# A change to a kernel

A Trainium2 kernel in raw Bass. Each change is traced through the code before it is run; then its result is given, and at the end why.

## The inputs

From the reference program:

~~~python
kernel_name = 'mk_adaln_attn_ffn_d1_seqx_r8_65ba74'
~~~

The reference program's inputs, by name, type and shape:

~~~text
x: float32 [4, 256, 256]
fside_BxSxS_0: float32 [4, 256, 256]
cond_512: float32 [4, 64]
L0_cond_w: float32 [256]
L0_cond_u: float32 [256]
L0_attn_Wq: float32 [256, 2048]
L0_attn_Wk: float32 [256, 512]
L0_attn_Wv: float32 [256, 512]
L0_attn_Wg: float32 [2048, 4]
L0_attn_Wd: float32 [512, 4]
L0_attn_Wo: float32 [2048, 256]
L0_cond2_w: float32 [256]
L0_cond2_u: float32 [256]
L0_ffn_gate_weight: float32 [64, 256]
L0_ffn_gate_up_weights: float32 [64, 256, 192]
L0_ffn_down_weights: float32 [64, 96, 256]
~~~

## The kernel

This version passes the check below. Parts that the changes do not touch are left out, as marked.

~~~python
from contextlib import ExitStack
import numpy as np
import concourse.bass as bass
from concourse import mybir
ALU = mybir.AluOpType
ACT = mybir.ActivationFunctionType
AX = mybir.AxisListType
F32 = mybir.dt.float32
F32R = mybir.dt.float32r
P = 128
KIB = 1024
BIG = float(2.0 ** 100)
# ... lines 13 to 17 left out
def adaln_attn_ffn(nc, x, side, cond, w1, u1, Wq, Wk, Wv, Wg, Wd, Wo, w2, u2, gate_w, gate_up, down, out):
    NB, T, C = x.shape
# ... lines 20 to 22 left out
    NTB = NT // P
    KV = Wg.shape[1]
    HD = P
    H = Wq.shape[1] // HD
    G = H // KV
    NE, _, I2 = gate_up.shape
    I = I2 // 2
    TD = cond.shape[1]
    TOPK = 8
    SCALE = float(HD) ** -0.5
    NU = NB * KV
# ... lines 34 to 40 left out
    empty_d = nc.dram_tensor("empty_rows", [NB, KV, T], F32, kind="Internal").ap()
    comb_d = nc.dram_tensor("combine_rows", [NE, NT], F32, kind="Internal").ap()
    with ExitStack() as ctx:
# ... lines 44 to 48 left out
        def sem(name):
            return ctx.enter_context(nc.semaphore(name))
# ... lines 51 to 73 left out
        wu = tiny("wu", [P, 8])
# ... lines 75 to 89 left out
        ekv = at("ekv", [P, CC, T], take(2 * KIB))
# ... lines 91 to 94 left out
        nb_ = at("nbk", [P, CC, T + 8], take(CC * (T + 8) * 4))
# ... lines 96 to 100 left out
        wqh = at("wqh", [P, CC, H * HD], take(16 * KIB), F32R)
        wql = at("wql", [P, CC, H * HD], take(16 * KIB), F32R)
# ... lines 103 to 128 left out
        wq_raw = at("wq_raw", [P, CC, H * HD], r1)
        pth = [at(f"pth{i}", [P, BANK], r1 + 4 * KIB * i, F32R) for i in range(3)]
        ptl = [at(f"ptl{i}", [P, BANK], r1 + 4 * KIB * i + 2 * KIB, F32R) for i in range(3)]
        emp = [at(f"emp{i}", [P, KV, P], r1 + 12 * KIB + 2 * KIB * i, F32R) for i in range(2)]
        side_tm = at("side_tm", [P, NTB, C], r3)
        x_tm = at("x_tm", [P, NTB, C], r3 + 8 * KIB)
# ... lines 135 to 137 left out
        gw_rows = at("gw_rows", [NE, C], row_off)
# ... lines 139 to 142 left out
        cond_b = at("cond_b", [P, NB * TD], k0)
# ... lines 144 to 172 left out
        combT = at("combT", [NE, NT], take(4 * KIB))
        rmx = at("rmx", [P, NTB], take(32))
        rtop = at("rtop", [P, NTB, TOPK], take(256))
        rs8 = at("rs8", [P, NTB], take(32))
# ... lines 177 to 184 stand in the diff
        turned_act = sem("turned_act")
        tf_sum = sem("tf_sum")
        tf_ready = sem("tf_ready")
        dec_ready = sem("dec_ready")
        wkv_hi, wkv_lo = sem("wkv_hi"), sem("wkv_lo")
        wq_hi, wq_lo = sem("wq_hi"), sem("wq_lo")
        dve_seq = sem("dve_seq")
        act_seq = sem("act_seq")
        cond_in = sem("cond_in")
        cond_exp = sem("cond_exp")
        cond_uv = sem("cond_uv")
        cond_scan = sem("cond_scan")
        cond_sum = sem("cond_sum")
        h_full, h_hi, h_lo = sem("h_full"), sem("h_hi"), sem("h_lo")
        proj_done, proj_hi, proj_lo = sem("proj_done"), sem("proj_hi"), sem("proj_lo")
        gate_exp = sem("gate_exp")
        bias_ready = sem("bias_ready")
# ... lines 202 to 207 stand in the diff
        ot_done, ot_copied = sem("ot_done"), sem("ot_copied")
        out_done, x_added = sem("out_done"), sem("x_added")
        gu_loaded = [sem("gu_loaded0"), sem("gu_loaded1")]
        w_hi, w_lo = sem("w_hi"), sem("w_lo")
        sig2_ready, h2_full, h2_hi, h2_lo = sem("sig2_ready"), sem("h2_full"), sem("h2_hi"), sem("h2_lo")
        rt_logits, rt_shift, rt_exp, rt_comb, rt_turned, rt_copied, rt_stored = (
            sem(n) for n in ("rt_logits", "rt_shift", "rt_exp", "rt_comb", "rt_turned", "rt_copied", "rt_stored"))
        wb_loaded = [sem(f"wb_loaded{j}") for j in range(FK)]
        u_ready = sem("u_ready")
        gu_done, silu_done, a_ready, a_hi, a_lo, dn_done = (
            sem(n) for n in ("gu_done", "silu_done", "a_ready", "a_hi", "a_lo", "dn_done"))
        y_ready, y_turned, y_copied, stored = (sem(n) for n in ("y_ready", "y_turned", "y_copied", "stored"))
        def round_projs(u):
            b, n = divmod(u, KV)
            r = [("Q", u + 2, i) for i in range(2)] if u + 2 < NU else []
# ... lines 223 to 255 stand in the diff
            d = sum(s[0] in by_dve for s in startup[:k])
            return d, k - d
        block = ctx.enter_context(nc.Block())
# ... lines 259 to 279 stand in the diff
                sp.dma_start(bias_d[b].rearrange("n (t p) -> (n t) p", p=P), brow[:]).then_inc(rows_stored, 16)
                sp.wait_ge(empty_ready, b + 1)
                sp.dma_start(empty_d[b].rearrange("n (t p) -> (n t) p", p=P), erow[:]).then_inc(rows_stored, 16)
                sp.wait_ge(rows_stored, 32 * (b + 1))
                if b >= 2:
                    sp.wait_ge(logits, 3 * KV * (b - 1))
# ... lines 286 to 296 stand in the diff
            def load_wb(g, first=False):
                for j in range(FK):
                    if not first:
                        sp.wait_ge(a_ready, g * STEPS - STEPS + 2 * j + 2)
                    e0, r0 = divmod(j * P, I)
                    n0 = I - r0
                    for e, p0, p1 in ((e0, 0, n0), (e0 + 1, n0, P)):
                        sp.dma_start(wb[j][p0:p1, :], comb_d[bass.ds(g * EG + e, 1), :].to_broadcast([p1 - p0, NT])).then_inc(wb_loaded[j], 16)
# ... lines 305 to 319 left out
            for i in range(4):
                sp.wait_ge(y_copied, i + 1)
                sp.dma_start(tm(out, 0)[:, 0:2, :] if i == 0 else out.rearrange("b (j p) c -> p (b j) c", p=P)[:, 2 * i:2 * i + 2, :],
# ... lines 323 to 325 left out
        def _(pool):
# ... lines 327 to 330 left out
            def f32(a):
                return a.bitcast(F32)
            def cond_products(job):
                n = job_no[job]
                b = job[1]
                pool.wait_ge(cond_exp, n + 1)
                nc.gpsimd.tensor_tensor(eukv[:], euk[:], vT[:, :, b * T:(b + 1) * T], ALU.mult).then_inc(cond_uv, 1)
            def cond_sums(job):
                n = job_no[job]
                pool.wait_ge(cond_scan, n + 1)
                pool.wait_ge(cond_uv, n + 1)
# ... lines 342 to 348 stand in the diff
            def normalise(u):
                pool.wait_ge(recips, u + 1)
                for lg, c in ((lg0, 0), (lg1, 1)):
                    t = lg[u % 2]
# ... lines 353 to 379 stand in the diff
                for j in range(CC):
                    pool.wait_ge(w_hi, g * 3 + (j + 1))
                    src = gu_raw[par][:, :, j, :].rearrange("p e (s i) -> p s e i", s=2)
                    hi = f32(guh[par][:, j]).rearrange("p s (e i) -> p s e i", e=EG)
                    lo = gul[par][:, j].rearrange("p s (e i) -> p s e i", e=EG)
                    for s in range(2):
                        ins = nc.gpsimd.tensor_tensor(lo[:, s], src[:, s], hi[:, s], ALU.subtract)
                    ins.then_inc(w_lo, 1)
                pool.wait_ge(w_hi, g * 3 + 3)
                nc.gpsimd.tensor_tensor(dnl[par][:], dn_raw[par][:], f32(dnh[par][:]), ALU.subtract).then_inc(w_lo, 1)
# ... lines 390 to 395 left out
        def _(act):
# ... lines 397 to 403 left out
            copy = lambda o_, i_, s=1.0: nc.scalar.activation(o_, i_, ACT.Copy, scale=s)
            def empty_startup(k):
                what, a, c = startup[k]
                act.wait_ge(turned, k + 1)
                p = bank_of(k)
                if what == "x":
                    s_ = slice(a * BANK, (a + 1) * BANK)
                    act.wait_ge(turned, k + 1)
                    copy(xT[:, c, s_], p)
                    return nc.scalar.activation(sig[:, c, s_], p, ACT.Sigmoid)
                if what == "gw":
                    return copy(gwT[:], p[:, 0:CC * NE].rearrange("p (c e) -> p c e", c=CC))
                if what == "wq":
                    return copy(wT[:, 2 * a:2 * a + 2, :], p.rearrange("p (m c) -> p m c", m=2))
                if what == "wv":
                    return copy(wvT[:, 2 * a:2 * a + 2, :], p.rearrange("p (m c) -> p m c", m=2))
                return copy(wgd[:], p[:, 0:CC * 2 * KV].rearrange("p (c e) -> p c e", c=CC))
            def proj_hi_part(j):
                kind, i, h = j
                k = order[j]
                act.wait_ge(proj_done, k + 1)
                p = ps[:, k % 2, :]
                if kind == "Q":
                    if i == 0 and h == 0:
                        act.wait_ge(wkv_lo, 2)
                    copy(qh[:, 2 * h:2 * h + 2, :], p.rearrange("p (m t) -> p m t", m=2), -SCALE).then_inc(proj_hi, 1)
                elif kind == "K":
                    if i == 1 and h == 0:
                        act.wait_ge(turned, len(startup))
                    copy(kh[i % 2][:, 2 * h:2 * h + 2, :], p.rearrange("p (m t) -> p m t", m=2)).then_inc(proj_hi, 1)
                elif kind == "V":
                    copy(vh[i % 2][:, h, :], p).then_inc(proj_hi, 1)
                elif kind == "G":
                    copy(gd[:], p[:, 0:TB * 2 * KV].rearrange("p (t e) -> p t e", t=TB)).then_inc(proj_hi, 1)
                    act.wait_ge(proj_lo, k + 1)
                    nc.scalar.activation(gs[:], ge[:], ACT.Exp).then_inc(gate_exp, 1)
                else:
                    if i > 0:
                        act.wait_ge(rows_stored, 32 * i)
                    copy(brow[:], p[0:8, 0:P]).then_inc(proj_hi, 1)
            def cond_exps(job):
                act.wait_ge(cond_in, job_no[job] + 1)
                nc.scalar.activation(ek[:], ek[:], ACT.Exp)
                nc.scalar.activation(euk[:], euk[:], ACT.Exp).then_inc(cond_exp, 1)
            def h_hi_part(b):
                act.wait_ge(h_full, b + 1)
                copy(hh[:, b % 2], hf[:, b % 2]).then_inc(h_hi, 1)
            def softmax_exp(u):
                for i in range(3):
                    act.wait_ge(logits, 3 * u + i + 1)
                    heads = range(G) if i == 0 else range(2 * (i - 1), 2 * i)
                    for h in heads:
                        t = (lg0 if i == 0 else lg1)[u % 2][:, h, :]
                        c = h if i == 0 else G + h
# ... lines 458 to 511 stand in the diff
                if j < CC:
                    src = gu_raw[par][:, :, j, :].rearrange("p e (s i) -> p s e i", s=2)
                    dst = guh[par][:, j].rearrange("p s (e i) -> p s e i", e=EG)
                    for s in range(2):
                        ins = copy(dst[:, s], src[:, s])
                    ins.then_inc(w_hi, 1)
                else:
                    copy(dnh[par][:], dn_raw[par][:]).then_inc(w_hi, 1)
            for j in range(3):
                split_hi(0, 0, j)
            act.wait_ge(x_added, NU)
            for hf_ in range(2):
                s_ = slice(hf_ * HALF, (hf_ + 1) * HALF)
                nc.scalar.activation(sig2[:, :, s_], xT[:, :, s_], ACT.Sigmoid).then_inc(sig2_ready, 1)
            for hf_ in range(2):
                s_ = slice(hf_ * HALF, (hf_ + 1) * HALF)
                act.wait_ge(h2_full, hf_ + 1)
                copy(h2h[:, :, s_], h2f[:, :, s_]).then_inc(h2_hi, 1)
            act.wait_ge(rt_shift, 1)
            nc.scalar.activation(rex[:], rl[:], ACT.Exp).then_inc(rt_exp, 1)
            for i in range(2):
                act.wait_ge(rt_turned, i + 1)
                copy(combT[:, i * BANK:(i + 1) * BANK], ps[0:NE, 1 + i, :]).then_inc(rt_copied, 1)
            def ffn_pair(pp, first=False, last=False):
                for s in range(2 * STEPS):
# ... lines 537 to 547 left out
                    copy(ah[s % 2][:], aact[s % 2][:]).then_inc(a_hi, 1)
# ... lines 549 to 552 left out
            for i in range(4):
                act.wait_ge(y_turned, i + 1)
                copy(osb[:, 2 * i:2 * i + 2, :], ps[:, 4 + i, :].rearrange("p (t c) -> p t c", t=2)).then_inc(y_copied, 1)
        @block.vector
        def _(dve):
# ... lines 558 to 564 left out
            def empty_startup(k):
                what, a, c = startup[k]
                dve.wait_ge(turned, k + 1)
                if what == "side":
                    return V.tensor_copy(vT[:, c, a * BANK:(a + 1) * BANK], ps[:, k % 8, :])
                return V.tensor_copy(wu[:], ps[:, k % 8, 0:8])
            def cond_part(c, b, part):
                n = job_no[(c, b)]
                v = vT[:, :, b * T:(b + 1) * T]
                d = lambda cc: decay[:, c, cc, b:b + 1]
                if part == 0:
                    V.tensor_scalar(ek[:], v, EXP_CAP, None, ALU.min)
                    for cc in range(CC):
                        ucol = wu[:, 4 * c + 2 + cc:4 * c + 3 + cc]
                        ins = V.tensor_scalar(euk[:, cc, :], v[:, cc, :], ucol, EXP_CAP, ALU.add, ALU.min)
                    ins.then_inc(cond_in, 1)
                elif part == 1:
                    dve.wait_ge(cond_exp, n + 1)
                    link(V.tensor_tensor(ekv[:], ek[:], v, ALU.mult))
                    for cc in range(CC):
                        dd = d(cc).to_broadcast([P, T])
                        V.tensor_tensor_scan(out=nf[:, cc, :], data0=dd, data1=ekv[:, cc, :], initial=0.0, op0=ALU.mult, op1=ALU.add)
                        ins = V.tensor_tensor_scan(out=df[:, cc, :], data0=dd, data1=ek[:, cc, :], initial=0.0, op0=ALU.mult, op1=ALU.add)
                    link(ins)
# ... lines 589 to 605 stand in the diff
                        V.tensor_tensor(hf[:, b % 2], nf[:], sig[:, :, b * T:(b + 1) * T], ALU.mult).then_inc(h_full, 1)
                    else:
                        link(V.scalar_tensor_tensor(out=sig[:, :, b * T:(b + 1) * T], in0=nf[:], scalar=ofac[:, b:b + 1], in1=df[:], op0=ALU.mult, op1=ALU.mult))
            def rev(a):
                return a[:, ::-1]
            def h_lo_part(b):
                dve.wait_ge(h_hi, b + 1)
                V.tensor_tensor(hl[:, b % 2], hf[:, b % 2], f32(hh[:, b % 2]), ALU.subtract).then_inc(h_lo, 1)
            def proj_lo_part(j):
                kind, i, h = j
                k = order[j]
                dve.wait_ge(proj_hi, k + 1)
                p = ps[:, k % 2, :]
                if kind == "Q":
                    s_ = slice(2 * h, 2 * h + 2)
                    V.scalar_tensor_tensor(out=ql[:, s_, :], in0=p.rearrange("p (m t) -> p m t", m=2), scalar=-SCALE,
                                           in1=f32(qh[:, s_, :]), op0=ALU.mult, op1=ALU.subtract).then_inc(proj_lo, 1)
                elif kind == "K":
                    s_ = slice(2 * h, 2 * h + 2)
                    V.tensor_tensor(kl[i % 2][:, s_, :], p.rearrange("p (m t) -> p m t", m=2), f32(kh[i % 2][:, s_, :]),
                                    ALU.subtract).then_inc(proj_lo, 1)
                elif kind == "V":
                    V.tensor_tensor(vl[i % 2][:, h, :], p, f32(vh[i % 2][:, h, :]), ALU.subtract).then_inc(proj_lo, 1)
                elif kind == "G":
                    V.tensor_scalar(ge[:], gd[:, :, 0:KV], -1.0, SIG_CAP, ALU.mult, ALU.min).then_inc(proj_lo, 1)
                    dve.wait_ge(gate_exp, i + 1)
                    link(V.tensor_scalar(gs[:], gs[:], 1.0, None, ALU.add))
                    link(V.reciprocal(gs[:], gs[:]))
                    link(V.scalar_tensor_tensor(out=gs[:], in0=gs[:], scalar=FLT_MIN, in1=gs[:], op0=ALU.is_ge, op1=ALU.mult))
                    link(V.tensor_tensor(gb[:], gs[:], gd[:, :, KV:2 * KV], ALU.mult))
                    link(V.scalar_tensor_tensor(out=gs[:], in0=gb[:], scalar=FLT_MIN, in1=gb[:], op0=ALU.is_ge, op1=ALU.mult))
                    link(V.tensor_scalar(gb[:], gs[:], FLT_MIN, -BIG, ALU.is_ge, ALU.mult))
                    V.scalar_tensor_tensor(out=bneg[:].rearrange("p n t -> p t n"), in0=gb[:], scalar=BIG, in1=gs[:],
                                           op0=ALU.add, op1=ALU.subtract).then_inc(bias_ready, 1)
                else:
                    V.tensor_tensor_scan(out=bscan[:], data0=brow[:], data1=brow[:], initial=FLT_BIG, op0=ALU.min,
                                         op1=ALU.min).then_inc(proj_lo, 1)
                    dve.wait_ge(proj_lo, k + 1)
                    if i > 0:
                        dve.wait_ge(rows_stored, 32 * i)
                    V.tensor_scalar(erow[:], bscan[:], BIG / 2, 1.0 / T, ALU.is_ge, ALU.mult).then_inc(empty_ready, 1)
            def make_logits(u):
# ... lines 648 to 651 left out
                for i in range(3):
                    dve.wait_ge(scores, 3 * u + i + 1)
                    heads = range(G) if i == 0 else range(2 * (i - 1), 2 * i)
                    for h in heads:
                        if i == 0:
                            s, t, m, c = ps[:, 2, h * P:(h + 1) * P], lg0[u % 2][:, h, :], bm0[b % 2][:, n, :], h
                        else:
                            s, t, m, c = ps[:, 2 + i, (h % 2) * T:(h % 2 + 1) * T], lg1[u % 2][:, h, :], bm1[b % 2][:, n, :], G + h
                        ins = V.tensor_tensor_reduce(t, s, m, 1.0, FLT_BIG, ALU.add, ALU.min, mneg[:, u % 2, c:c + 1])
                    ins.then_inc(logits, 1)
            def row_sums(u):
                dve.wait_ge(exps, 3 * u + 3)
                link(V.scalar_tensor_tensor(out=rsum[:, u % 2, 0:G], in0=mneg[:, u % 2, 0:G], scalar=float(T - P) / BIG,
                                            in1=rsum[:, u % 2, 0:G], op0=ALU.mult, op1=ALU.add))
# ... lines 666 to 679 stand in the diff
            V.tensor_scalar(ofac[:], tf[:], 0.2, 0.8, ALU.mult, ALU.add)
            for c in range(2):
# ... lines 682 to 726 stand in the diff
                dve.wait_ge(sig2_ready, hf_ + 1)
                V.tensor_tensor(h2f[:, :, s_], sig2[:, :, s_], sig[:, :, s_], ALU.mult).then_inc(h2_full, 1)
            for hf_ in range(2):
                s_ = slice(hf_ * HALF, (hf_ + 1) * HALF)
                dve.wait_ge(h2_hi, hf_ + 1)
                V.tensor_tensor(h2l[:, :, s_], h2f[:, :, s_], f32(h2h[:, :, s_]), ALU.subtract).then_inc(h2_lo, 1)
# ... lines 733 to 735 left out
            V.tensor_tensor(rl[:], lgt, rmx[:].unsqueeze(2).to_broadcast([P, NTB, NE]), ALU.subtract).then_inc(rt_shift, 1)
# ... lines 737 to 743 left out
            link(V.tensor_tensor(rsel[:], rex[:], rrep[:], ALU.subtract))
            link(V.tensor_reduce(rs8[:], rsel[:], AX.X, ALU.add))
            link(V.reciprocal(ri8[:], rs8[:]))
            V.tensor_tensor(rcomb[:], rsel[:], ri8[:].unsqueeze(2).to_broadcast([P, NTB, NE]), ALU.mult).then_inc(rt_comb, 1)
            def ffn_pair(pp, first=False, last=False):
                for s in range(2 * STEPS):
# ... lines 750 to 754 left out
                    V.tensor_tensor(uact[s % 2][:], ps[:, 6 + s % 2, :], wb[j][:, half * HALF:(half + 1) * HALF], ALU.mult).then_inc(u_ready, 1)
                    dve.wait_ge(u_ready, q + 1)
                    dve.wait_ge(silu_done, q + 1)
                    V.tensor_tensor(aact[s % 2][:], sact[s % 2][:], uact[s % 2][:], ALU.mult).then_inc(a_ready, 1)
                    dve.wait_ge(a_hi, q + 1)
                    V.tensor_tensor(al[s % 2][:], aact[s % 2][:], f32(ah[s % 2][:]), ALU.subtract).then_inc(a_lo, 1)
# ... lines 761 to 765 left out
            for hf_ in range(2):
                for m in range(CC):
                    xs = xT[:, m, hf_ * HALF:(hf_ + 1) * HALF]
                    V.tensor_tensor(xs, ps[:, 2 * m + hf_, :], xs, ALU.add).then_inc(y_ready, 1)
        @block.tensor
        def _(pe):
# ... lines 772 to 777 left out
            for k, (what, a, c) in enumerate(startup):
                p = ps[:, k % 8, :]
                if k >= 8:
                    d_, a_ = emptied_before(k - 7)
                    pe.wait_ge(turned_dve, d_)
# ... lines 783 to 789 stand in the diff
                elif what == "wu":
                    pe.wait_ge(ld_wu, 64)
                    ins = T_(p[:, 0:8], wu_rows[:], 8)
                elif what == "gw":
                    pe.wait_ge(ld_gw, 16)
                    for i in range(CC):
                        ins = T_(p[:, i * NE:(i + 1) * NE], gw_rows[:, i * P:(i + 1) * P], NE)
                elif what in ("wq", "wv"):
                    pe.wait_ge(ld_wq if what == "wq" else ld_wkv, 16 if what == "wq" else 32)
                    raw, n = (wq_raw, H) if what == "wq" else (wv_raw, KV)
                    for m in range(2):
                        for cc in range(CC):
                            cols = raw[:, cc, :].rearrange("p (r m) -> p m r", m=n)[:, 2 * a + m, :]
                            ins = T_(p[:, (m * CC + cc) * P:(m * CC + cc + 1) * P], cols)
                else:
                    pe.wait_ge(ld_wg, 32)
                    pe.wait_ge(turned_act, sum(s[0] not in by_dve for s in startup) - 1)
                    for cc in range(CC):
                        for m in range(H):
                            nc.tensor.matmul(p[:, cc * 2 * KV:cc * 2 * KV + KV], wT[:, m, cc * P:(cc + 1) * P], wg_sb[:, m, :],
                                             start=(m == 0), stop=(m == H - 1))
                        for m in range(KV):
                            ins = nc.tensor.matmul(p[:, cc * 2 * KV + KV:(cc + 1) * 2 * KV], wvT[:, m, cc * P:(cc + 1) * P], wd_sb[:, m, :],
                                                   start=(m == 0), stop=(m == KV - 1))
                ins.then_inc(turned, 1)
            def proj(j):
                kind, i, h = j
# ... lines 817 to 819 left out
                if k == 0:
                    pe.wait_ge(turned_act, sum(s[0] not in by_dve for s in startup))
                    pe.wait_ge(turned_dve, 5)
                if k >= 2:
                    pe.wait_ge(proj_lo, k - 1)
                if kind == "G":
                    pe.wait_ge(h_full, b + 1)
                    for t in range(TB):
                        for cc in range(CC):
                            ins = nc.tensor.matmul(p[:, t * 2 * KV:(t + 1) * 2 * KV], hf[:, b % 2, cc, t * P:(t + 1) * P], wgd[:, cc, :],
                                                   start=(cc == 0), stop=(cc == CC - 1))
                elif kind == "B":
                    pe.wait_ge(bias_ready, b + 1)
                    ins = T_(p[0:8, 0:P], bneg[:].rearrange("p n t -> p (n t)"))
                elif kind == "V":
                    if i == 0:
                        pe.wait_ge(wkv_lo, 2)
                    pe.wait_ge(h_lo, b + 1)
                    for cc in range(CC):
                        s_ = slice(h * P, (h + 1) * P)
                        ins = mm3(p, (hh[:, b % 2, cc, s_], hl[:, b % 2, cc, s_]), (wvh[:, cc, :], wvl[:, cc, :]), cc == 0, cc == CC - 1)
# ... lines 841 to 848 stand in the diff
                            s_ = slice(head * HD, (head + 1) * HD)
                            ins = mm3(p[:, m * T:(m + 1) * T], (wh[:, cc, s_], wl[:, cc, s_]), (hh[:, b % 2, cc, :], hl[:, b % 2, cc, :]),
                                      cc == 0, cc == CC - 1)
                ins.then_inc(proj_done, 1)
            def make_scores(u):
                b, n = divmod(u, KV)
                pe.wait_ge(proj_lo, order[("Q", u, 1)] + 1)
                for i in range(3):
                    if u:
                        pe.wait_ge(logits, 3 * (u - 1) + i + 1)
                    heads = range(G) if i == 0 else range(2 * (i - 1), 2 * i)
                    for h in heads:
                        if i == 0:
                            o_, qs, kk = ps[:, 2, h * P:(h + 1) * P], slice(0, P), P
                        else:
                            o_, qs, kk = ps[:, 2 + i, (h % 2) * T:(h % 2 + 1) * T], slice(P, T), T
                        ins = mm3(o_, (qh[:, h, qs], ql[:, h, qs]), (kh[b % 2][:, n, 0:kk], kl[b % 2][:, n, 0:kk]), True, True)
                    ins.then_inc(scores, 1)
            def turn_probs(u):
                for i in range(3):
# ... lines 869 to 871 left out
                    for h in range(G):
                        src = lg0[u % 2][:, h, :] if i == 0 else lg1[u % 2][:, h, (i - 1) * P:i * P]
                        ins = T_(ps[:, 5 + i, h * P:(h + 1) * P], src)
                    ins.then_inc(pt_done, 1)
            def weigh_values(u):
                b, n = divmod(u, KV)
# ... lines 878 to 884 stand in the diff
                p3 = p.rearrange("p (g q) -> p g q", g=G)
                nc.tensor.matmul(p3, val(1)[0], e_, start=False, stop=False)
                nc.tensor.matmul(p3, val(1)[1], e_, start=False, stop=True).then_inc(ot_done, 1)
# ... lines 888 to 890 left out
            def project_out(u):
                b, n = divmod(u, KV)
                pe.wait_ge(ot_copied, 2 * u + 2)
                if u == 0:
                    pe.wait_ge(ld_wo, 16)
                for m in range(CC):
                    for h in range(G):
                        ins = nc.tensor.matmul(ps[:, 7, m * T:(m + 1) * T], wo_sb[:, n * G + h, m * P:(m + 1) * P], oT[:, h, :],
                                               start=(h == 0), stop=(h == G - 1))
                ins.then_inc(out_done, 1)
            for j in first_projs[:8]:
                proj(j)
            make_scores(0)
            for j in first_projs[8:]:
                proj(j)
            make_scores(1)
# ... lines 907 to 916 stand in the diff
                project_out(u)
            pe.wait_ge(h2_full, 2)
            for t in range(NTB):
                for cc in range(CC):
                    ins = nc.tensor.matmul(ps[:, 0, t * NE:(t + 1) * NE], h2f[:, cc, t * P:(t + 1) * P], gwT[:, cc, :],
                                           start=(cc == 0), stop=(cc == CC - 1))
            ins.then_inc(rt_logits, 1)
            pe.wait_ge(h2_lo, 2)
            def gate_up_step(pp, s, first=False):
# ... lines 926 to 931 left out
                for x_ in range(2):
                    for cc in range(CC):
                        ts = slice(half * HALF, (half + 1) * HALF)
                        fs = slice(j * P, (j + 1) * P)
                        ins = mm3(ps[:, 4 + 2 * x_ + s % 2, :], (guh[g][:, cc, x_, fs], gul[g][:, cc, x_, fs]),
                                  (h2h[:, cc, ts], h2l[:, cc, ts]), cc == 0, cc == CC - 1)
# ... lines 938 to 1005 left out
~~~

## The check

Each version is built for the chip and then run in the instruction-level simulator with its race detector on. The run must end, and the outputs must be finite and agree with the reference within bounds. A version can fail by a data race, a semaphore race, a deadlock, NaN or inf, wrong values, a read of memory that it has not written, or a refusal by the build. The simulator fills memory that was never written with NaN and refuses most reads of bytes that still belong to an earlier tile. The race detector takes semaphore waits and drains, with what follows from them, as order. Queue order serves between TensorE's matmuls and transposes, except in the row-tile case below; on another engine it does not order a compute instruction's write after an earlier compute instruction's read, whatever the distance. It also counts as data races, when nothing orders them, two engines on one PSUM bank and 32-partition quadrant, reads included; two matmuls from different row tiles of one tiling mode into one bank and quadrant; and two Pool instructions in which different Q7 cores both read or both write the same 16 partitions, the cores being counted from each operand's start partition. A wait on an engine's compute instruction covers its earlier compute instructions. Most reads of SBUF or PSUM bytes last written under another tensor's name are refused, padding included.

## Change 1, to the kernel above

~~~diff
--- before.py
+++ after.py
@@ -177,8 +177,9 @@
         ri8 = at("ri8", [P, NTB], take(32))
         osb = at("osb", [P, NTB, C], take(8 * KIB))
         assert o <= 206 * KIB, o / KIB
-        ld_side, ld_x, ld_cond, ld_wu, ld_gw, ld_wg, ld_wq, ld_wkv, ld_wo = (
-            sem(n) for n in ("ld_side", "ld_x", "ld_cond", "ld_wu", "ld_gw", "ld_wg", "ld_wq", "ld_wkv", "ld_wo"))
+        ld_side, ld_x = [sem("ld_side0"), sem("ld_side1")], [sem("ld_x0"), sem("ld_x1")]
+        ld_cond, ld_wu, ld_gw, ld_wg, ld_wq, ld_wkv, ld_wo = (
+            sem(n) for n in ("ld_cond", "ld_wu", "ld_gw", "ld_wg", "ld_wq", "ld_wkv", "ld_wo"))
         ident_ready = sem("ident_ready")
         turned = sem("turned")
         turned_dve = sem("turned_dve")
@@ -202,6 +203,7 @@
         empty_ready = sem("empty_ready")
         rows_stored = sem("rows_stored")
         bm_loaded = [sem("bm_loaded0"), sem("bm_loaded1")]
+        em_loaded = [sem("em_loaded0"), sem("em_loaded1")]
         bm_ready = sem("bm_ready")
         scores, logits, exps, recips, norms = (sem(n) for n in ("scores", "logits", "exps", "recips", "norms"))
         pt_done, pt_hi, pt_lo = sem("pt_done"), sem("pt_hi"), sem("pt_lo")
@@ -223,33 +225,21 @@
             if b + 1 < NB and n == 0:
                 r += [("G", b + 1, 0), ("K", b + 1, 0), ("K", b + 1, 1)]
             if b + 1 < NB and n == 1:
-                r += [("V", b + 1, 0), ("V", b + 1, 1), ("B", b + 1, 0)]
+                r += [("B", b + 1, 0), ("V", b + 1, 0), ("V", b + 1, 1)]
             return r
         first_projs = [("G", 0, 0), ("K", 0, 0), ("K", 0, 1), ("V", 0, 0), ("V", 0, 1), ("B", 0, 0),
                        ("Q", 0, 0), ("Q", 0, 1), ("Q", 1, 0), ("Q", 1, 1)]
         order = {}
         for j in first_projs + [j for u in range(NU) for j in round_projs(u)]:
             order[j] = len(order)
-        jobs = [(0, 0), (0, 1), (0, 2), (0, 3), (1, 0), (1, 1), (1, 2), (1, 3)]
+        jobs = [(0, 0), (0, 1), (0, 2), (1, 0), (0, 3), (1, 1), (1, 2), (1, 3)]
         job_no = {j: i for i, j in enumerate(jobs)}
+        PARTS = 5
+        round_jobs = [(c, b, part) for c, b in jobs[2:] for part in range(PARTS)]
         def round_parts(u):
-            if u < 4:
-                return [(0, 2, u)]
-            if u < 8:
-                return [(0, 3, u - 4), (1, 0, u - 4)]
-            k = (u - 8) * 2 if u < 12 else 8 + (u - 12)
-            return [(1, 1 + q // 4, q % 4) for q in ([k, k + 1] if u < 12 else [k])]
-        def round_parts(u):
-            if u < 4:
-                return [(0, 2, u)]
-            if u < 6:
-                return [(0, 3, 2 * (u - 4)), (0, 3, 2 * (u - 4) + 1)]
-            k = [0, 2, 4, 6, 8, 10, 11, 12, 13, 15][u - 6:]
-            q0 = k[0]
-            q1 = k[1] if len(k) > 1 else 16
-            return [(1, q // 4, q % 4) for q in range(q0, q1)]
-        startup = ([("side", 0, 0), ("side", 0, 1), ("wu", 0, 0), ("x", 0, 0), ("x", 0, 1),
-                    ("side", 1, 0), ("side", 1, 1), ("x", 1, 0), ("x", 1, 1), ("gw", 0, 0)]
+            return round_jobs[2 * u:2 * u + 1], round_jobs[2 * u + 1:2 * u + 2]
+        startup = ([("side", 0, 0), ("side", 0, 1), ("x", 0, 0), ("x", 0, 1), ("side", 1, 0), ("side", 1, 1),
+                    ("wu", 0, 0), ("x", 1, 0), ("x", 1, 1), ("gw", 0, 0)]
                    + [("wq", m, 0) for m in range(H // 2)] + [("wv", m, 0) for m in range(KV // 2)] + [("wgd", 0, 0)])
         by_dve = ("side", "wu")
         def emptied_before(k):
@@ -259,21 +249,19 @@
         @block.sync
         def _(sp):
             tm = lambda a, q: a.rearrange("b (j p) c -> p (b j) c", p=P)[:, 4 * q:4 * q + 4, :]
-            sp.dma_start(side_tm[:, 0:4, :], tm(side, 0)).then_inc(ld_side, 16)
+            sp.dma_start(side_tm[:, 0:4, :], tm(side, 0)).then_inc(ld_side[0], 16)
+            sp.dma_start(x_tm[:, 0:4, :], tm(x, 0)).then_inc(ld_x[0], 16)
+            sp.dma_start(cond_b[:], cond.rearrange("(o b) d -> o (b d)", o=1).to_broadcast([P, NB * TD])).then_inc(ld_cond, 16)
             for i, v in enumerate((w1, u1, w2, u2)):
                 sp.dma_start(wu_rows[2 * i:2 * i + 2, :], v.rearrange("(a p) -> a p", p=P)).then_inc(ld_wu, 16)
-            sp.dma_start(cond_b[:], cond.rearrange("(o b) d -> o (b d)", o=1).to_broadcast([P, NB * TD])).then_inc(ld_cond, 16)
-            sp.dma_start(x_tm[:, 0:4, :], tm(x, 0)).then_inc(ld_x, 16)
+            sp.dma_start(side_tm[:, 4:8, :], tm(side, 1)).then_inc(ld_side[1], 16)
+            sp.dma_start(x_tm[:, 4:8, :], tm(x, 1)).then_inc(ld_x[1], 16)
             sp.dma_start(wk_raw[:], Wk.rearrange("(a p) n -> p a n", p=P)).then_inc(ld_wkv, 16)
             sp.dma_start(wv_raw[:], Wv.rearrange("(a p) n -> p a n", p=P)).then_inc(ld_wkv, 16)
             sp.dma_start(wq_raw[:], Wq.rearrange("(a p) n -> p a n", p=P)).then_inc(ld_wq, 16)
-            sp.wait_ge(ld_side, 16)
-            sp.dma_start(side_tm[:, 4:8, :], tm(side, 1)).then_inc(ld_side, 16)
-            sp.wait_ge(ld_x, 16)
-            sp.dma_start(x_tm[:, 4:8, :], tm(x, 1)).then_inc(ld_x, 16)
+            sp.dma_start(gw_rows[:], gate_w).then_inc(ld_gw, 16)
             sp.dma_start(wg_sb[:], Wg.rearrange("(p m) n -> p m n", p=P)).then_inc(ld_wg, 16)
             sp.dma_start(wd_sb[:], Wd.rearrange("(p m) n -> p m n", p=P)).then_inc(ld_wg, 16)
-            sp.dma_start(gw_rows[:], gate_w).then_inc(ld_gw, 16)
             sp.dma_start(wo_sb[:], Wo.rearrange("(m p) n -> p m n", p=P)).then_inc(ld_wo, 16)
             for b in range(NB):
                 sp.wait_ge(proj_hi, order[("B", b, 0)] + 1)
@@ -286,11 +274,12 @@
                     sp.wait_ge(ot_done, 2 * KV * (b - 1))
                 else:
                     sp.wait_ge(turned, len(startup))
-                    sp.wait_ge(wq_lo, 1)
                 row = lambda d, n: d[b:b + 1, :, 0:n].to_broadcast([P, KV, n])
                 sp.dma_start(bm1[b % 2][:], row(bias_d, T)).then_inc(bm_loaded[b % 2], 16)
                 sp.dma_start(bm0[b % 2][:], row(bias_d, P)).then_inc(bm_loaded[b % 2], 16)
-                sp.dma_start(emp[b % 2][:].bitcast(F32), row(empty_d, P)).then_inc(bm_loaded[b % 2], 16)
+                if b < 2:
+                    sp.wait_ge(wq_lo, KV)
+                sp.dma_start(emp[b % 2][:].bitcast(F32), row(empty_d, P)).then_inc(em_loaded[b % 2], 16)
             def load_raw(g, par):
                 sp.dma_start(gu_raw[par][:], gate_up[bass.ds(g * EG, EG)].rearrange("e (a p) n -> p e a n", p=P)).then_inc(gu_loaded[par], 16)
                 sp.dma_start(dn_raw[par][:], down.rearrange("e i c -> (e i) c")[bass.ds(g * (EG * I), EG * I), :].rearrange("(f p) c -> p f c", p=P)).then_inc(gu_loaded[par], 16)
@@ -342,7 +331,7 @@
                 nc.gpsimd.tensor_tensor(nf[:], nf[:], eukv[:], ALU.add).then_inc(cond_sum, 1)
                 nc.gpsimd.tensor_tensor(df[:], df[:], euk[:], ALU.add).then_inc(cond_sum, 1)
             def masks(b):
-                pool.wait_ge(bm_loaded[b % 2], 48 * (b // 2 + 1))
+                pool.wait_ge(bm_loaded[b % 2], 32 * (b // 2 + 1))
                 for m in (bm0[b % 2][:], bm1[b % 2][:, :, P:T]):
                     nc.gpsimd.affine_select(out=m, in_=m, compare_op=ALU.is_ge, fill=BIG, base=0,
                                             pattern=[[0, KV], [-1, P]], channel_multiplier=1).then_inc(bm_ready, 1)
@@ -353,27 +342,34 @@
                     w = t.shape[2]
                     nc.gpsimd.tensor_tensor(t[:], t[:], rinv[:, u % 2, c * G:c * G + G].unsqueeze(2).to_broadcast([P, G, w]),
                                             ALU.mult).then_inc(norms, 1)
+            def wq_low(n):
+                pool.wait_ge(wq_hi, n + 1)
+                w = slice(n * G * HD, (n + 1) * G * HD)
+                nc.gpsimd.tensor_tensor(wql[:, :, w], wq_raw[:, :, w], f32(wqh[:, :, w]), ALU.subtract).then_inc(wq_lo, 1)
+            cond_products((0, 0))
             pool.wait_ge(wkv_hi, 1)
             nc.gpsimd.tensor_tensor(wkl[:], wk_raw[:], f32(wkh[:]), ALU.subtract).then_inc(wkv_lo, 1)
+            cond_sums((0, 0))
             pool.wait_ge(wkv_hi, 2)
             nc.gpsimd.tensor_tensor(wvl[:], wv_raw[:], f32(wvh[:]), ALU.subtract).then_inc(wkv_lo, 1)
-            cond_products((0, 0))
-            cond_sums((0, 0))
-            pool.wait_ge(wq_hi, 1)
-            nc.gpsimd.tensor_tensor(wql[:], wq_raw[:], f32(wqh[:]), ALU.subtract).then_inc(wq_lo, 1)
+            wq_low(0)
+            wq_low(1)
+            cond_products((0, 1))
             masks(0)
-            cond_products((0, 1))
             cond_sums((0, 1))
+            wq_low(2)
+            wq_low(3)
             normalise(0)
             for u in range(NU):
                 b, n = divmod(u, KV)
                 if u + 1 < NU:
                     normalise(u + 1)
-                for c, jb, part in round_parts(u):
-                    if part == 0:
-                        cond_products((c, jb))
-                    if part == 2:
-                        cond_sums((c, jb))
+                for slot in round_parts(u):
+                    for c, jb, part in slot:
+                        if part == 0:
+                            cond_products((c, jb))
+                        if part == 2:
+                            cond_sums((c, jb))
                 if n == 1 and b + 1 < NB:
                     masks(b + 1)
             def split_lo(g, par):
@@ -458,54 +454,60 @@
                         ins = nc.scalar.activation(t, t, ACT.Exp, bias=mneg[:, u % 2, c:c + 1], scale=-1.0,
                                                    accum_out=rsum[:, u % 2, c:c + 1])
                     ins.then_inc(exps, 1)
-            for k in (3, 4):
+            for k in (2, 3, 7, 8):
                 empty_startup(k).then_inc(turned_act, 1)
             act.wait_ge(tf_sum, 1)
             nc.scalar.activation(tf[:], tfsum[:], ACT.Sigmoid).then_inc(tf_ready, 1)
-            for k in (7, 8):
-                empty_startup(k).then_inc(turned_act, 1)
-            act.wait_ge(turned_dve, 3)
+            act.wait_ge(turned_dve, 5)
             wcols = wu[:].rearrange("p (i s c) -> p i s c", i=2, s=2)[:, :, 0, :]
             link(nc.scalar.activation(edec[:], wcols, ACT.Exp))
             nc.scalar.activation(edec[:], edec[:], ACT.Exp, scale=-1.0).then_inc(dec_ready, 1)
+            cond_exps((0, 0))
             act.wait_ge(ld_wkv, 32)
-            cond_exps((0, 0))
             copy(wkh[:], wk_raw[:]).then_inc(wkv_hi, 1)
             copy(wvh[:], wv_raw[:]).then_inc(wkv_hi, 1)
-            act.wait_ge(ld_wq, 16)
-            copy(wqh[:], wq_raw[:]).then_inc(wq_hi, 1)
-            for k in range(9, len(startup)):
+            for k in range(9, len(startup) - 3):
+                empty_startup(k).then_inc(turned_act, 1)
+            for n in range(KV):
+                w = slice(n * G * HD, (n + 1) * G * HD)
+                copy(wqh[:, :, w], wq_raw[:, :, w]).then_inc(wq_hi, 1)
+            for k in range(len(startup) - 3, len(startup)):
                 empty_startup(k).then_inc(turned_act, 1)
             h_hi_part(0)
-            for j in first_projs[:6]:
+            for j in first_projs[:8]:
                 proj_hi_part(j)
             cond_exps((0, 1))
-            for j in first_projs[6:8]:
-                proj_hi_part(j)
-            h_hi_part(1)
             softmax_exp(0)
             for j in first_projs[8:]:
                 proj_hi_part(j)
             softmax_exp(1)
+            h_hi_part(1)
             for u in range(NU):
+                early, late = round_parts(u)
                 for i in range(3):
                     act.wait_ge(pt_done, 3 * u + i + 1)
                     copy(pth[i][:], ps[:, 5 + i, :]).then_inc(pt_hi, 1)
                 projs = round_projs(u)
-                for j in projs[:2]:
+                nq = 2 if u + 2 < NU else 0
+                for c, jb, part in early:
+                    if part == 0:
+                        cond_exps((c, jb))
+                    if part == 4 and c == 0:
+                        h_hi_part(jb)
+                for j in projs[:nq]:
                     proj_hi_part(j)
                 for i in range(2):
                     act.wait_ge(ot_done, 2 * u + i + 1)
                     copy(oT[:, :, i * P:(i + 1) * P], ps[:, 5 + i, :].rearrange("p (g q) -> p g q", g=G)).then_inc(ot_copied, 1)
-                for j in projs[2:]:
+                for j in projs[nq:]:
                     proj_hi_part(j)
-                for c, jb, part in round_parts(u):
+                if u + 2 < NU:
+                    softmax_exp(u + 2)
+                for c, jb, part in late:
                     if part == 0:
                         cond_exps((c, jb))
-                    if part == 3 and c == 0:
+                    if part == 4 and c == 0:
                         h_hi_part(jb)
-                if u + 2 < NU:
-                    softmax_exp(u + 2)
             def split_hi(g, par, j):
                 if j == 0:
                     act.wait_ge(gu_loaded[par], (g // 2) * 32 + 32 if isinstance(g, int) else g * 16 + (32 - 16 * par))
@@ -589,17 +591,18 @@
                 elif part == 2:
                     for cc in range(CC):
                         dd = d(cc).to_broadcast([P, T])
-                        V.tensor_tensor_scan(out=nb_[:, cc, T - 1::-1] if False else rev(nb_[:, cc, 0:T]), data0=dd, data1=rev(ekv[:, cc, :]), initial=0.0, op0=ALU.mult, op1=ALU.add)
+                        V.tensor_tensor_scan(out=rev(nb_[:, cc, 0:T]), data0=dd, data1=rev(ekv[:, cc, :]), initial=0.0, op0=ALU.mult, op1=ALU.add)
                         ins = V.tensor_tensor_scan(out=rev(db_[:, cc, 0:T]), data0=dd, data1=rev(ek[:, cc, :]), initial=0.0, op0=ALU.mult, op1=ALU.add)
                     link(ins)
                     for cc in range(CC):
                         V.scalar_tensor_tensor(out=nf[:, cc, :], in0=nb_[:, cc, 1:T + 1], scalar=d(cc), in1=nf[:, cc, :], op0=ALU.mult, op1=ALU.add)
                         ins = V.scalar_tensor_tensor(out=df[:, cc, :], in0=db_[:, cc, 1:T + 1], scalar=d(cc), in1=df[:, cc, :], op0=ALU.mult, op1=ALU.add)
                     ins.then_inc(cond_scan, 1)
-                else:
+                elif part == 3:
                     dve.wait_ge(cond_sum, 2 * (n + 1))
                     link(V.tensor_scalar(df[:], df[:], 1e-8, None, ALU.max))
                     link(V.reciprocal(df[:], df[:]))
+                else:
                     if c == 0:
                         link(V.scalar_tensor_tensor(out=nf[:], in0=nf[:], scalar=ofac[:, b:b + 1], in1=df[:], op0=ALU.mult, op1=ALU.mult))
                         dve.wait_ge(turned_act, 4)
@@ -666,14 +669,14 @@
                 V.reciprocal(rinv[:, u % 2, :], rsum[:, u % 2, :]).then_inc(recips, 1)
             V.memset(nb_[:, :, T:T + 8], 0.0)
             link(V.memset(db_[:, :, T:T + 8], 0.0))
-            for k in (0, 1, 2):
+            for k in (0, 1):
                 empty_startup(k).then_inc(turned_dve, 1)
             dve.wait_ge(ld_cond, 16)
             V.tensor_reduce(tfsum[:], cond_b[:].rearrange("p (b d) -> p b d", b=NB), AX.X, ALU.add).then_inc(tf_sum, 1)
-            dve.wait_ge(turned_dve, 3)
+            for k in (4, 5, 6):
+                empty_startup(k).then_inc(turned_dve, 1)
+            dve.wait_ge(turned_dve, 5)
             cond_part(0, 0, 0)
-            for k in (5, 6):
-                empty_startup(k).then_inc(turned_dve, 1)
             dve.wait_ge(tf_ready, 1)
             dve.wait_ge(dec_ready, 1)
             link(V.tensor_scalar(dfac[:], tf[:], 0.5, 0.5, ALU.mult, ALU.add))
@@ -682,45 +685,44 @@
                 for cc in range(CC):
                     ins = V.tensor_scalar(decay[:, c, cc, :], dfac[:], edec[:, c, cc:cc + 1], None, ALU.mult)
             link(ins)
-            for part in (1, 2, 3):
+            for part in range(1, PARTS):
                 cond_part(0, 0, part)
             h_lo_part(0)
-            dve.wait_ge(turned_dve, 5)
-            for j in first_projs[:5]:
+            for j in first_projs[:8]:
                 proj_lo_part(j)
-            cond_part(0, 1, 0)
-            proj_lo_part(first_projs[5])
-            cond_part(0, 1, 1)
-            cond_part(0, 1, 2)
-            for j in first_projs[6:8]:
-                proj_lo_part(j)
-            cond_part(0, 1, 3)
-            h_lo_part(1)
+            for part in range(3):
+                cond_part(0, 1, part)
             make_logits(0)
             for j in first_projs[8:]:
                 proj_lo_part(j)
             row_sums(0)
             make_logits(1)
+            cond_part(0, 1, 3)
+            cond_part(0, 1, 4)
+            h_lo_part(1)
             for u in range(NU):
                 b, n = divmod(u, KV)
+                early, late = round_parts(u)
                 for i in range(3):
                     dve.wait_ge(pt_hi, 3 * u + i + 1)
                     V.tensor_tensor(ptl[i][:], ps[:, 5 + i, :], f32(pth[i][:]), ALU.subtract).then_inc(pt_lo, 1)
                 if u + 1 < NU:
                     row_sums(u + 1)
+                for part in early:
+                    cond_part(*part)
                 for j in round_projs(u):
                     proj_lo_part(j)
-                for part in round_parts(u):
-                    cond_part(*part)
                 if u + 2 < NU:
                     make_logits(u + 2)
+                for part in late:
+                    cond_part(*part)
                 dve.wait_ge(out_done, u + 1)
                 if u:
                     dve.wait_ge(x_added, u)
                 xs = xT[:, :, b * T:(b + 1) * T]
                 V.tensor_tensor(xs, ps[:, 7, :].rearrange("p (m t) -> p m t", m=CC), xs, ALU.add).then_inc(x_added, 1)
-                for c, jb, part in round_parts(u):
-                    if part == 3 and c == 0:
+                for c, jb, part in early + late:
+                    if part == 4 and c == 0:
                         h_lo_part(jb)
             for hf_ in range(2):
                 s_ = slice(hf_ * HALF, (hf_ + 1) * HALF)
@@ -783,7 +785,7 @@
                     if a_:
                         pe.wait_ge(turned_act, a_)
                 if what in ("side", "x"):
-                    pe.wait_ge(ld_side if what == "side" else ld_x, 16 * (a + 1))
+                    pe.wait_ge((ld_side if what == "side" else ld_x)[a], 16)
                     src = side_tm if what == "side" else x_tm
                     for i in range(4):
                         ins = T_(p[:, i * P:(i + 1) * P], src[:, 4 * a + i, c * P:(c + 1) * P])
@@ -841,8 +843,10 @@
                 else:
                     wh, wl = (wqh, wql) if kind == "Q" else (wkh, wkl)
                     pe.wait_ge(h_lo, b + 1)
-                    if k < 10:
-                        pe.wait_ge(wq_lo if kind == "Q" else wkv_lo, 1)
+                    if kind == "Q" and i < KV:
+                        pe.wait_ge(wq_lo, i + 1)
+                    if k < 3:
+                        pe.wait_ge(wkv_lo, 1)
                     for m in range(2):
                         head = (i % KV) * G + 2 * h + m if kind == "Q" else 2 * h + m
                         for cc in range(CC):
@@ -878,7 +882,7 @@
                 hd = slice(n * HD, (n + 1) * HD)
                 val = lambda t: (vh[b % 2][:, t, hd], vl[b % 2][:, t, hd])
                 pe.wait_ge(pt_lo, 3 * u + 1)
-                pe.wait_ge(bm_loaded[b % 2], 48 * (b // 2 + 1))
+                pe.wait_ge(em_loaded[b % 2], 16 * (b // 2 + 1))
                 p = ps[:, 5, :]
                 mm3(p, val(0), (pth[0][:], ptl[0][:]), True, False)
                 e_ = emp[b % 2][:, n:n + 1, :].to_broadcast([P, G, P])
@@ -907,10 +911,11 @@
             for u in range(NU):
                 turn_probs(u)
                 projs = round_projs(u)
-                for j in projs[:2]:
+                nq = 2 if u + 2 < NU else 0
+                for j in projs[:nq]:
                     proj(j)
                 weigh_values(u)
-                for j in projs[2:]:
+                for j in projs[nq:]:
                     proj(j)
                 if u + 2 < NU:
                     make_scores(u + 2)
~~~

### Trace

1. The diff in order.
 - Semaphores: `ld_side` and `ld_x` become lists of two, and `em_loaded[2]` is new.
 - `round_projs`: B now precedes V.
 - `jobs`: order changed, with five parts and two slots a round.
 - `startup`: `wu` moves from k=2 to k=6.
 - SP: load order changes, two load waits go, and `emp` gets its own semaphore and `wq_lo, KV`.
 - Pool: wql is made in KV slices, and the job and mask order changes.
 - ACT: wqh is made in slices, the prologue order changes, and rounds use early/late slots.
 - DVE: part 3 splits into parts 3 and 4, and the prologue and round order changes.
 - PE: per-half load waits, per-slice `wq_lo` waits, `em_loaded`, and `nq`.

2. Sizes. `wqh` of `take(16 * KIB)` with CC=2 gives H=16. Four K heads (`2 * h + m`) and the score slices give KV=4 and G=4. The old schedule covers sixteen rounds, so NB=4, NU=16, T=256. Startup has 10+8+2+1=21 entries: side 0,1; x 2,3; side 4,5; wu 6; x 7,8; gw 9; wq 10–17; wv 18,19; wgd 20.

3. Loads. Could a wait be met by a mix of two DMAs? `ld_side[a]` and `ld_x[a]` each get one DMA and are waited at 16. `ld_wkv` is waited only at its full 32, `ld_wu` at 64 and `ld_wg` at 32. The two removed SP waits ordered only increments of the once-shared semaphores. This closes.

4. Startup drains. DVE empties 0,1,4,5,6 and ACT empties 2,3,7,8, then 9–17, then 18–20, both ascending, so the counts of `emptied_before` match. At k=8 PE needs d=1, a=0; at k=14 (bank 6) it needs `startup[:7]`, d=5. DVE reaches 4,5,6 after only `ld_cond`. wgd waits `turned_act` 15, which wv at 19 supplies. DVE's `turned_act, 4` is exactly the four x drains before the Sigmoid. ACT's `turned_dve, 5` now includes wu, which `edec` reads. No cycle.

5. The wqh copy lost `act.wait_ge(ld_wq, 16)`. Does anything else order it after the DMA? ACT has just drained k=17 through `act.wait_ge(turned, k + 1)`, and PE incremented `turned` for it after `ld_wq, 16`. The order carries through.

6. wq slices. `wq_low(n)` waits `wq_hi, n + 1` and writes columns n*512 to n*512+511. PE Q for i<4 uses heads i*4 to i*4+3, the same columns, after `wq_lo, i + 1`. Later Q projections follow Q3. K runs at order 1 and 2, both inside `k < 3`, so `wkv_lo, 1` still holds; V keeps `wkv_lo, 2`. The sliced subtraction is SBUF only, legal on Pool.

7. Overlay of `wq_raw`. It occupies r1 to r1+16 KiB; pth/ptl take the first 12 KiB and emp the last 4. emp's DMA waits `wq_lo, KV`, which covers Pool's four reads and, through `wq_hi`, ACT's; `turned, len(startup)` covers PE's. For pth, ACT waits `pt_done`, and the transposed logits come from `normalise(0)`, queued on Pool after `wq_low(3)`. The norms wait itself lies in omitted lines 869–871.

8. bm loads no longer wait for `wq_lo`. Could bm lie in wq_raw? Its address is omitted, but pth, ptl and emp fill all 16 KiB of r1 and live alongside bm, so bm is not there. The old wait also covered wkl and wvl on Pool; SP now gets that through `proj_hi` for B, which follows V and its `wkv_lo, 2`. The new bm count is 32 for two DMAs and em is 16 for one, scaled by b//2+1. For b≥2 `ot_done, 2 * KV * (b - 1)` frees emp.

9. Prologue deadlock.
 - Pool's `cond_sums((0, 0))` needs DVE part 2, which needs `cond_exp` 1, `tf_ready` and `dec_ready`; ACT gives all three before wkh.
 - Pool's `masks(0)` stands before `wq_low(2)`, while SP waits for `wq_lo` 4 only after issuing the bm loads, so that cycle is absent.
 - DVE issues parts 0–2 of (0,1) before `make_logits(0)`, so `cond_sums((0, 1))` gets `cond_scan` 2.
 - ACT does `cond_exps((0, 1))` after eight projections, which DVE also finishes first.
 - `h_hi_part(1)` follows `softmax_exp(1)`, which needs DVE's `make_logits(1)`, issued before part 3.
 It runs through.

10. Rounds. There are thirty parts: u=0 gets (0,2) 0 early and 1 late; u=1 gets 2,3; u=2 gets 4 and (1,0) 0; u=3 gets 1,2; u=4 gets 3,4. u=14 ends (1,3) and u=15 gets two empty slices.
 - Early 0: ACT waits `cond_in` from DVE after `row_sums(u + 1)`, fed by an earlier softmax.
 - u=1: Pool's sums follow DVE's early scan; late part 3 waits six `cond_sum`. Only then comes `masks(1)`, needed by `make_logits(4)` at u=2.
 - u=3: the late scan feeds Pool, which already did `normalise(4)`; DVE takes part 3 at u=4.
 - Late 0 at u=2: ACT finishes `softmax_exp(4)` first and DVE finishes `make_logits(4)` first.
 - Last trips: at u=14 `nq` is 0 and no projections exist, equally on PE, ACT and DVE.
 No cycle.

11. Reuse of scratch. May part 0 overwrite ek and euk while Pool reads euk? Part 3 of the preceding job has waited `2*(n+1)` of `cond_sum`. nf is read last by the hf multiply; the next part 1 waits `cond_exp`, which follows `cond_in` incremented later on DVE, so that read is covered. The split leaves `link(V.reciprocal(...))` before part 4. nf and Pool's sum are covered by part 3's wait.

12. hh, hl and hf reuse. b=2 is written at u=2: the last b=0 reader is Q3, projected at u=1, and both ACT (`proj_done`) and DVE (`proj_hi`) have consumed it. b=3 is written at u=7; Q7 was consumed at u=5. Needs are met: G2 and K2 at u=4, G3 at u=8. sig of batch b is overwritten by (1,b) after `h_lo_part(b)`, whose `h_hi` wait covers the hf multiply that read sig.

13. B before V. `order` is derived from the same list, so banks k%2 and `proj_lo, k - 1` follow. B's `bias_ready` comes from the previous round's G. brow reuse keeps `rows_stored, 32 * i`. vh[0] for b=2 is written at u=5, after weigh_values(3). qh is rewritten only after the softmax of the unit before, whose logits follow its scores. As the Trainium skill's PSUM page says, engines must be kept apart by bank and quadrant; banks 0–1, 2–4 and 5–7 retain their waits.

14. Weighing. No fault appears. The riskiest new access is the bm/emp loading after weaker waits; it is closed for emp by `sp.wait_ge(wq_lo, KV)` and for bm by the filled r1. Residual doubt sits in omitted addresses and waits. The forecast is a pass.

Verdict before the run: it passes the check (chance of passing: 83 in 100).

### Result

The version passed the check.

## Why change 1 passed

A near version failed with a data race:

~~~text
RaceCondition: Single-core race (core 0)
READ(hh_81) without proper synchronization with prior op WRITE(hh_81) which is Activation instruction #154, but this READ is only synchronized with Activation instructions through #145.
Prior Instruction I-854 : ACT Activation wait:S[h_full]>=4 out=[dt.float32r@hh_81_set+512:[[1024, 128], [1, 512]]] in=[dt.float32@hf_80_set+512:[[1024, 128], [1, 512]], 0, 1, 0] func=ActivationFunctionType.Copy  update:S[h_hi]++1
[cut]
~~~

From that version to this one:

~~~diff
--- before.py
+++ after.py
@@ -233,5 +233,5 @@
         for j in first_projs + [j for u in range(NU) for j in round_projs(u)]:
             order[j] = len(order)
-        jobs = [(0, 0), (0, 1), (0, 2), (0, 3), (1, 0), (1, 1), (1, 2), (1, 3)]
+        jobs = [(0, 0), (0, 1), (0, 2), (1, 0), (0, 3), (1, 1), (1, 2), (1, 3)]
         job_no = {j: i for i, j in enumerate(jobs)}
         PARTS = 5
~~~

The place most easily broken is `hh[:, b % 2]`: batches 1 and 3 share one half. Q projections of batch 1 are `("Q", u + 2, i)` for units 4 to 7, made in rounds 2 to 5, so `hh[:, 1]` must stay until round 5.

The passing line `jobs = [(0, 0), (0, 1), (0, 2), (1, 0), (0, 3), ...` gives (0, 3) places 10 to 14 of `round_jobs`. Its part 4 and `h_hi_part(3)` fall early in round 7, after ACT has taken unit 7's Q results through `proj_done`.

The near version puts (0, 3) at places 5 to 9, so `h_hi_part(3)` runs late in round 4, before unit 7's Q. Its message names exactly that write: `wait:S[h_full]>=4`, `hh_81_set+512`. The reader is cut off; it is likely PE's Q for unit 7, whose `pe.wait_ge(h_lo, b + 1)` asks only for 2. Such a read would likely take batch 3's data on a chip too (not run).

The kernel before the change also had (0, 3) fourth in `jobs`, but its part 3 ended in round 5, with `h_hi_part(3)` after `projs`. The deciding rule, that a wait must order the two accesses, comes from the check and the message; the reuse distance comes from the code.

The trace in hindsight. Step 12 decided it: "b=3 is written at u=7; Q7 was consumed at u=5" recounts correctly and is the margin the near version lost. Step 14 named the bm/emp loads as riskiest, while the near run broke at `hh`. Step 7 rested on the left-out norms wait and step 8 on left-out bm addresses. The pass settles both for the simulator only.

To carry over. When a software-pipelined job list is reordered or split into more parts, compute the round in which each job rewrites a two-deep buffer and compare it with the last round that projects from the old batch; a counting wait already met by the old batch does not protect it.
